# A change to a kernel

A Trainium2 kernel in raw Bass. Each change is traced through the code before it is run; then its result is given, and at the end why.

## The inputs

The reference program's inputs, by name, type and shape:

~~~text
x: float32 [16, 512, 128]
adj: float32 [512, 512]
L0_gnn_Wg0: float32 [128, 128]
L0_gnn_bg0: float32 [128]
L0_gnn_Wg1: float32 [128, 128]
L0_gnn_bg1: float32 [128]
L0_gnn_Wih: float32 [4, 512, 128]
L0_gnn_Whh: float32 [4, 512, 128]
L0_gnn_bih: float32 [4, 512]
L0_gnn_bhh: float32 [4, 512]
L1_gnn_W1: float32 [128, 128]
L1_gnn_b1: float32 [128]
L1_gnn_W2: float32 [128, 128]
L1_gnn_b2: float32 [128]
~~~

## The kernel

This version passes the check below. Parts that the changes do not touch are left out, as marked.

~~~python
from contextlib import ExitStack
import concourse.bass as bass
from concourse import mybir
ALU = mybir.AluOpType
ACT = mybir.ActivationFunctionType
F32 = mybir.dt.float32
U32 = mybir.dt.uint32
I32 = mybir.dt.int32
AX = mybir.AxisListType
P = 128
N = 512
NT = N // P
LS = 16
B = 16
D = 128
GROUPS = B // NT
LB = N // LS
SWEEPS = 36
STEPS = N - 2
DEFLATION_ROUNDS = 3
ROOT_STEPS = 10
LEVELS = [32, 64, 128, 256, 512]
NB = 16
def lstm_shape(p):
    nb = (1, 2, 2, 4)[p - 1]
    return nb, N // p, nb * (N // p), B // nb // 2
def first_live(k):
    return (k + 1) // 32 * 32
def folded(n):
    return P <= n < N
def job_counts():
    prods, asks, done, asked = {}, {}, 0, 0
    for lv, n in enumerate(LEVELS):
# ... lines 34 to 47 left out
PRODS, ASKS = job_counts()
def lstm_steps():
    return [(p, i, t) for p in range(1, 5) for i in range(lstm_shape(p)[3]) for t in range(p)]
STEPS_L = lstm_steps()
STEP_AT = {key: n for n, key in enumerate(STEPS_L)}
def inputs_ready(p, i):
    if p == 1:
        return 0
    last = (i + 1) * 2 * lstm_shape(p)[0] // (2 * lstm_shape(p - 1)[0]) - 1
    return 2 * (STEP_AT[p - 1, last, p - 2] + 1)
PE_SHARE = {"ax": 4.0, "h1": 2.0, "z": 2.0, "h2": 5.0}
GNN_WINDOWS = 12
def graph_order():
    order = [("ax", k) for k in range(NT)]
    for g in range(GROUPS):
        order += [("h1", 4 * g + j) for j in range(NT)]
        order += [("ax", 4 * g + 4 + j) for j in range(NT) if g + 1 < GROUPS]
        order += [(what, 4 * g + j) for what in ("z", "h2") for j in range(NT)]
    return order
# ... lines 67 to 79 left out
WINDOWS = windows()
def reflector_steps():
    low = range(NT - 1, 0, -1)
    steps = {lv: [] for lv in range(len(LEVELS))}
    steps[1] = [("gram", p) for p in range(NT)] + [("start", p) for p in range(NT)]
    for r in range(6):
        steps[2 if r < 3 else 3] += [("square", p) for p in range(NT)] + [("grow", p) for p in range(NT)]
    steps[3] += [("across", p) for p in range(NT)] + [("block", p) for p in range(NT)]
    for pb in low:
        steps[4] += [("front", pb)] + [("apply", pb, t) for t in range(pb, NT)]
    steps[4] += [("front", 0)] + [("finish", t) for t in range(NT)]
    steps[4] += [("flip", t) for t in range(NT)] + [("merge", t) for t in range(NT)]
    return steps
REFLECTORS = reflector_steps()
def copied_before(lv, n):
    steps = REFLECTORS[lv]
    if lv < 4:
        return max([i + 1 for i in range(n) if steps[i][1] == steps[n][1]], default=0)
    return max([i + 1 for i in range(n) if steps[i][0:1 + (steps[n][0] == "apply")] != steps[n][0:1 + (steps[n][0] == "apply")]], default=0)
R_BASE = {lv: sum(len(REFLECTORS[i]) for i in range(lv)) for lv in range(len(LEVELS) + 1)}
def program(nc, x, adj, wg0, bg0, wg1, bg1, wih, whh, bih, bhh, w1, b1, w2, b2, out):
    with ExitStack() as ctx:
        def sb(name, shape, dt=F32):
            return ctx.enter_context(nc.sbuf_tensor(name, shape, dt))
        def sem(name):
            return ctx.enter_context(nc.semaphore(name))
        bank = [ctx.enter_context(nc.psum_tensor(f"bank{i}", [P, N], F32)) for i in range(8)]
        lapw = sb("lapw", [P, NT, N + P]); lap = lapw[:, :, 0:N]; pan = lapw[:, :, N:].rearrange("p t (q j s) -> p t q j s", q=4, s=2)
        ident = sb("ident", [P, P]); pick = sb("pick", [P, 32])
        ones = sb("ones", [P, N])
# ... lines 110 to 112 left out
        pidxi = sb("pidxi", [P, 1], I32)
        fence = sb("fence", [P, 1])
        swap = sb("swap", [P, NT, NB, 2]); panx = sb("panx", [2 * NB, 2, N])
        pair = sb("pair", [P, N, 2]); vyrow = sb("vyrow", [P, N]); scrow = sb("scrow", [P, N]); gated = sb("gated", [P, 2]); inv = sb("inv", [P, 2])
        yz = sb("yz", [P, NT, 32 + 2 * NB]); tz = sb("tz", [P, NT, 1 + 2 * NB]); xn = sb("xn", [P, 4]); sq = sb("sq", [P, 2, NT])
        a1 = sb("a1", [P, NT]); ycol = sb("ycol", [P, NT]); pcol = sb("pcol", [P, NT])
        bm = sb("bm", [P, NT]); ats = sb("ats", [P, NT]); w0 = sb("w0", [P, NT]); jcol = sb("jcol", [P, 3, NT]); xp = sb("xp", [P, 2]); ts = sb("ts", [P, 8])
        tail = sb("tail", [P, N])
        vrow = sb("vrow", [P, N])
        shift = sb("shift", [P, 2])
        junk = sb("junk", [P, N])
        vcols = sb("vcols", [P, NT, N])
        diag_row = sb("diag_row", [P, N])
        off_row = sb("off_row", [P, N])
        tau_row = sb("tau_row", [P, N])
# ... lines 128 to 141 left out
        acols, gate_row = mix, vrow
# ... lines 143 to 150 left out
        ltm = sb("ltm", [P, NT, N]); onehot = sb("onehot", [P, NT, N])
# ... lines 152 to 163 left out
        dval = nc.dram_tensor("dval", (N,), F32, kind="Internal").ap()
# ... lines 165 to 175 left out
        wih_t = room[:, 4 * N:8 * N].rearrange("p (q n) -> p q n", q=4)
        whh_t = room[:, 0:4 * N].rearrange("p (q n) -> p q n", q=4)
        s_in = sem("s_in"); s_const = sem("s_const"); s_pool = sem("s_pool")
        dve_link = sem("dve_link")
        pre_ops = sem("pre_ops"); pre_prods = sem("pre_prods"); sqrt_in = sem("sqrt_in"); sqrt_out = sem("sqrt_out")
        a_ready = sem("a_ready"); norm_in = sem("norm_in"); tail_link = sem("tail_link"); tail_in = sem("tail_in"); tail_ps = sem("tail_ps"); v2_ready = sem("v2_ready"); edge_ready = sem("edge_ready"); p_ready = sem("p_ready"); w0_ready = sem("w0_ready"); norm_ps = sem("norm_ps"); norm_root = sem("norm_root"); rowz_ps = sem("rowz_ps")
        y_done = sem("y_done"); x_ready = sem("x_ready"); vy_ps = sem("vy_ps"); vy_saved = sem("vy_saved"); x2_ready = sem("x2_ready"); vp_ps = sem("vp_ps")
        w_ready = sem("w_ready"); w2_ready = sem("w2_ready"); panx_ps = sem("panx_ps"); panx_sb = sem("panx_sb"); update_ps = sem("update_ps"); updated = sem("updated")
        tri_link = sem("tri_link"); turns_done = sem("turns_done"); diag_in = sem("diag_in"); diag_ps = sem("diag_ps"); s_out = sem("s_out")
        block = ctx.enter_context(nc.Block())
        @block.sync
        def _(sp):
            sp.dma_start(lap, adj.rearrange("(t p) n -> p t n", p=P)).then_inc(s_in, 16)
# ... lines 189 to 218 left out
        def _(pool):
            pool.memset(ident[:], 0.0).then_inc(s_pool, 1)
            pool.memset(ones[:], 1.0).then_inc(s_const, 1)
            pool.iota(iotai[:], pattern=[[1, N]], base=0, channel_multiplier=0).then_inc(s_const, 1)
            pool.iota(pidxi[:], pattern=[[1, 1]], base=0, channel_multiplier=1).then_inc(s_const, 1)
# ... lines 224 to 227 left out
            def link(ins):
                n[0] += 1
                ins.then_inc(pool_link, 1)
                pool.wait_ge(pool_link, n[0])
# ... lines 232 to 237 left out
            linked = 0
            for k in range(STEPS):
                t0 = (k + 1) // P
                pool.wait_ge(a_ready, k + 1)
                if k:
                    pool.wait_ge(tail_ps, k)
                pool.tensor_tensor(sq[:, 0, t0:], acols[:, t0:, k], ltm[:, t0:, k + 1], ALU.mult).then_inc(tail_link, 1)
                linked += 1
                pool.wait_ge(tail_link, linked)
                if t0 == NT - 1:
                    pool.tensor_tensor(xn[:, 2:3], sq[:, 0, t0:], sq[:, 0, t0:], ALU.mult).then_inc(tail_in, 1)
                else:
                    pool.tensor_tensor(sq[:, 1, t0:], sq[:, 0, t0:], sq[:, 0, t0:], ALU.mult).then_inc(tail_link, 1)
                    linked += 1
                    for t in range(t0 + 1, NT - 1):
                        pool.wait_ge(tail_link, linked)
                        pool.tensor_tensor(sq[:, 1, t:t + 1], sq[:, 1, t:t + 1], sq[:, 1, t - 1:t], ALU.add).then_inc(tail_link, 1)
                        linked += 1
                    pool.wait_ge(tail_link, linked)
                    pool.tensor_tensor(xn[:, 2:3], sq[:, 1, NT - 1:], sq[:, 1, NT - 2:NT - 1], ALU.add).then_inc(tail_in, 1)
            pool.wait_ge(turns_done, 1)
            pool.tensor_copy(leaf_out, lz[:, :, ::-1].rearrange("l r j -> l j r")).then_inc(leaves_done, 1)
# ... lines 260 to 263 left out
            for p in range(NT):
                pool.wait_ge(refl_sb, R_BASE[1] + p + 1)
                pool.tensor_tensor(lap[:, p, P:2 * P], lap[:, p, 0:P], ltm[:, 0, 0:P], ALU.mult).then_inc(refl_low, 1)
        @block.scalar
        def _(act):
# ... lines 269 to 272 left out
            act.activation(sc[:, 0:1], degrow[:, 0:1], ACT.Sqrt)
            act.activation(disrow[:], degrow[:], ACT.Sqrt).then_inc(sqrt_out, 1)
            for i in range(2):
                for q in range(4):
                    act.wait_ge(wt_ps, 4 * i + q + 1)
                    act.activation((wih_t[:, q, :], whh_t[:, q, :])[i], bank[(2, 3, 5, 6)[q]][:], ACT.Copy).then_inc(wt_sb, 1)
            for k in range(STEPS):
                t0, j = (k + 1) // P, k % NB
                T = NT - t0
                act.wait_ge(norm_ps, k + 1)
                act.activation(ts[:, 0:1], bank[0][:, 0:1], ACT.Sqrt).then_inc(norm_root, 1)
                if k:
                    act.wait_ge(w_ready, k)
                    act.activation(swap[:, t0:, (k - 1) % NB, 1], pan[:, t0:, 0, (k - 1) % NB, 0], ACT.Copy).then_inc(w2_ready, 1)
                if j == 0 and k:
                    act.wait_ge(panx_ps, k // NB)
                    act.activation(panx[:, 0, t0 * P:], bank[1][0:2 * NB, t0 * P:], ACT.Copy)
                    act.activation(panx[:, 1, first_live(k):], bank[2][0:2 * NB, first_live(k):], ACT.Copy).then_inc(panx_sb, 1)
                    act.wait_ge(updated, k // NB)
                act.activation(tz[:, t0:, 0], lap[:, t0:, k + 1], ACT.Copy).then_inc(edge_ready, 1)
                act.wait_ge(x_ready, k + 1)
                act.activation(swap[:, t0:, j, 0], vcols[:, t0:, k], ACT.Copy)
                act.activation(pan[:, t0:, :, j, 1], vcols[:, t0:, k].unsqueeze(2).to_broadcast([P, T, 4]), ACT.Copy).then_inc(v2_ready, 1)
                act.wait_ge(p_ready, k + 1)
                act.activation(w0[:, t0:], pcol[:, t0:], ACT.Copy, scale=tau_row[:, k:k + 1]).then_inc(w0_ready, 1)
                act.wait_ge(a_ready, k + 2)
                act.activation(vyrow[:, k:k + 1], bank[3][:, 0:1], ACT.Copy).then_inc(vy_saved, 1)
            act.wait_ge(w_ready, STEPS)
            act.activation(swap[:, NT - 1:, (STEPS - 1) % NB, 1], pan[:, NT - 1:, 0, (STEPS - 1) % NB, 0], ACT.Copy).then_inc(w2_ready, 1)
            act.activation(tz[:, NT - 1:, 0], lap[:, NT - 1:, N - 1], ACT.Copy).then_inc(edge_ready, 1)
            def gnn(what, k):
# ... lines 304 to 331 left out
            def window(w):
                for job in WINDOWS[w]:
                    if isinstance(job, int):
                        lstm(job)
                    else:
                        gnn(*job)
            act.wait_ge(sums_ps, 1)
            act.activation(adj_sums[0:1, :], bank[0][0:1, :], ACT.Copy).then_inc(sums_sb, 1)
            for w in range(SWEEPS):
                act.wait_ge(root_in, 3 * w + 1)
                act.activation(lq[:, 14:16], lq[:, 12:14], ACT.Sqrt).then_inc(root_out, 1)
                act.wait_ge(root_in, 3 * w + 2)
                act.activation(bh[:, 1:2], bh[:, 0:1], ACT.Sqrt).then_inc(root_out, 1)
                if w < len(WINDOWS):
                    window(w)
                if w < len(WINDOWS) and isinstance(WINDOWS[w][-1], int):
                    act.activation(warm[:, 1:2], warm[:, 0:1], ACT.Sqrt)
                act.wait_ge(root_in, 3 * w + 3)
                act.activation(qr[:], qs[:], ACT.Sqrt).then_inc(root_out, 1)
            for w in range(SWEEPS, len(WINDOWS)):
                window(w)
            def first_norm(lv):
# ... lines 354 to 360 left out
                if lv == 1:
                    act.wait_ge(x1_link, 64)
                    act.activation(stat[:, 1, :], stat[:, 0, :], ACT.Copy, scale=-1.0 / D).then_inc(x1_link, 1)
                    act.wait_ge(x1_link, 65)
                    for n, (b, t, m) in enumerate(tiles):
                        if n >= NT:
                            act.wait_ge(x1_link, 65 + n - 3)
                        act.activation(vrow[:, t * D:(t + 1) * D], xs[:, b, t, :], ACT.Square, bias=m[:, 1, :], accum_out=m[:, 2, :]).then_inc(x1_link, 1)
                if lv == 2:
                    act.wait_ge(x1_link, 129)
                    act.activation(stat[:, 2, :], stat[:, 2, :], ACT.Copy, scale=1.0 / D, bias=1e-5).then_inc(x1_link, 1)
                    act.wait_ge(x1_link, 130)
                    act.activation(stat[:, 0, :], stat[:, 2, :], ACT.Sqrt).then_inc(var_root, 1)
# ... lines 374 to 406 left out
            def copy_vt(lv, n, job, dst):
                act.wait_ge(dc_prods, PRODS[lv, job])
                W = max(n, P)
                for t in range(NT):
                    g = t * P // W * W
                    m = act.activation(dst[:, t, g:g + W], bank[4 + t][:, 0:W], ACT.Copy)
                m.then_inc(vt_copied, 1)
            for lv, n in enumerate(LEVELS):
                F = N if n == N else n if folded(n) else NT * n
                copy_vt(lv, n, "turn1", vt2)
                act.wait_ge(dc_sqrt, lv * 2 + 1)
                act.activation(rows[:, 11, 1:1 + F], rows[:, 7, 1:1 + F], ACT.Sqrt).then_inc(dc_root, 1)
                copy_vt(lv, n, "turn2", vt)
                copy_vt(lv, n, "turn3", vt2)
                reflectors(lv)
                first_norm(lv)
                act.wait_ge(dc_sqrt, lv * 2 + 2)
                act.activation(cols[:, 31, :], cols[:, 30, :], ACT.Sqrt).then_inc(dc_root, 1)
                act.wait_ge(dc_prods, PRODS[lv, "nrm"])
                act.activation(cols[:, 31, :], bank[1][:, 36:40], ACT.Sqrt).then_inc(dc_root, 1)
                act.wait_ge(dc_prods, PRODS[lv, "turn4"])
                act.wait_ge(dc_scale, lv + 1)
                W = max(n, P)
# ... lines 430 to 436 left out
            def keep_q(g):
                for j in range(NT):
                    act.wait_ge(q_ps, 4 * g + j + 1)
                    act.activation(ga[:, j, :], bank[j][:], ACT.Copy).then_inc(q_sb, 1)
            keep_q(0)
            for g in range(GROUPS):
                for j in range(NT):
                    act.wait_ge(m_h, 4 * g + j + 1)
                    act.activation(lap[:, j, :], bank[4 + j][:], ACT.Relu, bias=b1col[:]).then_inc(m_hs, 1)
                if g:
                    act.wait_ge(var_ready, g + 1)
                    act.activation(stat[:, 1, 16 * g - 16:16 * g], stat[:, 0, 16 * g - 16:16 * g], ACT.Sqrt).then_inc(var_root, 1)
                if g + 1 < GROUPS:
                    keep_q(g + 1)
            act.wait_ge(var_ready, GROUPS + 1)
            act.activation(stat[:, 1, 48:64], stat[:, 0, 48:64], ACT.Sqrt).then_inc(var_root, 1)
        @block.tensor
        def _(pe):
# ... lines 455 to 480 left out
            m.then_inc(pre_prods, 1)
            def unit(k):
                return ident[:, (k + 1) % P:(k + 1) % P + 1].to_broadcast([P, 32])
            def everywhere(into, weights, column):
                for q in range(4):
                    m = pe.matmul(into[32 * q:32 * q + 32, :], weights, column, start=True, stop=True)
                return m
            for k in range(STEPS):
                t0, j = (k + 1) // P, k % NB
                T, c0 = NT - t0, t0 * P
                pe.wait_ge(norm_in, 2 * (k + 1))
                everywhere(bank[0][:, 0:2], ones[:, 0:32], xn[:, 0:2]).then_inc(norm_ps, 1)
                if k:
                    pe.wait_ge(w_ready, k)
                    pe.wait_ge(v2_ready, k)
                if j == 0 and k:
                    pe.wait_ge(w2_ready, k)
                    for t in range(t0, NT):
                        pe.transpose(bank[1][0:2 * NB, t * P:(t + 1) * P], lapw[:, t, N:N + 2 * NB], ident[:])
                        m = pe.transpose(bank[2][0:2 * NB, t * P:(t + 1) * P], swap[:, t, :, :].rearrange("p j s -> p (j s)"), ident[:])
                    m.then_inc(panx_ps, 1)
                    pe.wait_ge(panx_sb, k // NB)
                    for t in range(t0, NT):
                        pe.matmul(bank[4 + t][:, first_live(k):], panx[:, 0, t * P:(t + 1) * P], panx[:, 1, first_live(k):], start=True, stop=True).then_inc(update_ps, 1)
                    pe.wait_ge(updated, k // NB)
                for t in range(t0, NT):
                    strips = lapw[:, t, c0:].rearrange("p (u q i) -> p u q i", q=4, i=32)
                    for q in range(4):
                        m = pe.matmul(bank[1][32 * q:32 * q + 32, 0:(T + 1) * 32].rearrange("p (u i) -> p u i", i=32),
                                      acols[:, t, k:k + 1].to_broadcast([P, 32]), strips[:, :, q, :], start=(t == t0), stop=(t == NT - 1))
                m.then_inc(y_done, 1)
                if j:
                    everywhere(bank[2][:, 0:2 * j], unit(k), lapw[:, t0, N:N + 2 * j]).then_inc(rowz_ps, 1)
                if k:
                    pe.wait_ge(vy_saved, k)
                pe.wait_ge(tail_in, k + 1)
                everywhere(bank[4][:, 0:1], ones[:, 0:32], xn[:, 2:3]).then_inc(tail_ps, 1)
                pe.wait_ge(x_ready, k + 1)
                everywhere(bank[3][:, 0:1], ones[:, 0:32], xp[:, 0:1]).then_inc(vy_ps, 1)
                pe.wait_ge(x2_ready, k + 1)
                everywhere(bank[2][:, 4 * NB:4 * NB + 1], ones[:, 0:32], xp[:, 1:2]).then_inc(vp_ps, 1)
            j = STEPS % NB
            pe.wait_ge(w_ready, STEPS)
            pe.wait_ge(v2_ready, STEPS)
            everywhere(bank[2][:, 0:2 * j], unit(STEPS), lapw[:, NT - 1, N:N + 2 * j]).then_inc(rowz_ps, 1)
            pe.wait_ge(diag_in, 1)
            for t in range(NT):
# ... lines 528 to 595 left out
            def cell_of(into, *pairs):
                for i, (a, b) in enumerate(pairs):
                    m = pe.matmul(into, a, b, start=(i == 0), stop=(i == len(pairs) - 1))
                return m
# ... lines 600 to 648 left out
                def spread(seeds, into, job):
                    pe.wait_ge(dc_ops, ASKS[lv, job])
                    w = min(n, P)
                    for t in range(NT):
                        m = pe.matmul(into[:, t * w:(t + 1) * w], mask, seeds[:, t, 0:w], start=True, stop=True)
                    m.then_inc(dc_prods, 1)
                def fold(seeds, into, job):
                    if not folded(n):
                        return spread(seeds, into, job)
                    pe.wait_ge(dc_ops, ASKS[lv, job])
                    win = win128 if n == P else win256
                    top = P - every
                    for u in range(wt):
                        for g in range(groups):
                            m = pe.matmul(into[:, u * P:(u + 1) * P], win[:, top - g * every:top - g * every + P], seeds[:, g * wt + u, 0:P],
                                          start=(g == 0), stop=(g == groups - 1))
                    m.then_inc(dc_prods, 1)
                def move(job):
                    pe.wait_ge(dc_ops, ASKS[lv, job])
                    for mt in range(NT):
                        g = mt // wt * wt
                        for kt in range(g, g + wt):
                            m = pe.matmul(bank[1][:, 4 * mt:4 * mt + 4], ga[:, kt, (mt - g) * P:(mt - g + 1) * P], cols[:, 0:4, kt],
                                          start=(kt == g), stop=(kt == g + wt - 1))
                    m.then_inc(dc_prods, 1)
                def turn(by, src, at):
                    if at:
                        pe.wait_ge(vt_copied, at)
                    for mt in range(NT):
                        g = mt // wt * wt
                        for kt in range(g, g + wt):
                            m = pe.matmul(bank[4 + mt][:, 0:W], by[:, kt, (mt - g) * P:(mt - g + 1) * P], src[:, kt, g * P:g * P + W],
                                          start=(kt == g), stop=(kt == g + wt - 1))
                    m.then_inc(dc_prods, 1)
# ... lines 683 to 743 left out
            def to_spectrum(g):
                for j in range(NT):
                    if g:
                        pe.wait_ge(q_sb, 4 * (g - 1) + j + 1)
                    for t in range(NT):
                        m = pe.matmul(bank[j][:], xs[:, 4 * g + j, t, :], vt2[:, t, :], start=(t == 0), stop=(t == NT - 1))
                    m.then_inc(q_ps, 1)
# ... lines 751 to 770 left out
        def _(dve):
            V = nc.vector
            cnt = [0]
            def link(ins):
                cnt[0] += 1
                ins.then_inc(dve_link, 1)
                dve.wait_ge(dve_link, cnt[0])
# ... lines 778 to 832 left out
                m = V.tensor_scalar(onehot[:, t, :], iota[:], gidx[:, t:t + 1], None, ALU.is_equal)
            link(V.tensor_copy(pick[:], ident[:, 0:32]))
            for q in range(1, 4):
                link(V.tensor_tensor(pick[:], pick[:], ident[:, 32 * q:32 * q + 32], ALU.add))
            V.memset(lapw[:, :, N:], 0.0)
            V.memset(swap[:], 0.0)
            V.memset(pair[:], 0.0)
            link(V.memset(scrow[:], 0.0))
            steps = [0]
            def put(ins):
                steps[0] += 1
                ins.then_inc(tri_link, 1)
                return steps[0]
            def after(at):
                dve.wait_ge(tri_link, at)
            bcol_ = pole_gap
            V.tensor_copy(bcol_[:, :, 0], lap[:, :, 0])
            V.tensor_tensor(acols[:, :, 0], lap[:, :, 0], ltm[:, :, 0], ALU.mult).then_inc(a_ready, 1)
            def norms(k):
                t0, e = (k + 1) // P, (k + 1) % P
                a = acols[:, t0:, k]
                dve.wait_ge(a_ready, k + 1)
                V.tensor_tensor(xn[:, 1:2], acols[:, t0, k:k + 1], ident[:, e:e + 1], ALU.mult).then_inc(norm_in, 1)
                V.tensor_tensor_reduce(jcol[:, 0, t0:], a, a, 1.0, 1e-32, ALU.mult, ALU.add, xn[:, 0:1]).then_inc(norm_in, 1)
            norms(0)
            adds = 0
            rowz = 0
            def panel_rows(row, j, T):
                return row[:, 0:2 * j].unsqueeze(1).to_broadcast([P, T, 2 * j])
            def panel_cols(j, t0):
                return swap[:, t0:, 0:j, :].rearrange("p t j s -> p t (j s)")
            for k in range(STEPS):
                t0, j = (k + 1) // P, k % NB
                T, c0 = NT - t0, t0 * P
                v, a_ = vcols[:, t0:, k], acols[:, t0:, k]
                if j == 0 and k:
                    for t in range(t0, NT):
                        adds += 1
                        dve.wait_ge(update_ps, adds)
                        m = V.tensor_tensor(lap[:, t, first_live(k):], lap[:, t, first_live(k):], bank[4 + t][:, first_live(k):], ALU.add)
                    m.then_inc(updated, 1)
                dve.wait_ge(norm_root, k + 1)
                put(V.reciprocal(ts[:, 3:4], ts[:, 0:1]))
                a = put(V.tensor_scalar(ts[:, 1:2], bank[0][:, 1:2], 0.0, 0.5, ALU.is_ge, ALU.subtract))
                after(a)
                a = put(V.tensor_scalar(ts[:, 4:5], ts[:, 3:4], bank[0][:, 0:1], ts[:, 0:1], ALU.mult, ALU.add))
                after(a)
                a = put(V.tensor_tensor(pair[:, k, 0:1], ts[:, 4:5], ts[:, 1:2], ALU.mult))
                b = put(V.scalar_tensor_tensor(pair[:, k, 1:2], ts[:, 4:5], ts[:, 1:2], bank[0][:, 1:2], ALU.mult, ALU.add))
                after(a)
                vdone = put(V.scalar_tensor_tensor(v, onehot[:, t0:, k + 1], pair[:, k, 0:1], a_, ALU.mult, ALU.add))
                after(b)
                put(V.reciprocal(inv[:], pair[:, k, :]))
                dve.wait_ge(y_done, k + 1)
                a = put(V.tensor_tensor(yz[:, t0:, 0:32], bank[1][:, 0:T * 32].rearrange("p (t i) -> p t i", i=32),
                                        pick[:].unsqueeze(1).to_broadcast([P, T, 32]), ALU.mult))
                if j:
                    dve.wait_ge(w2_ready, k)
                    dve.wait_ge(v2_ready, k)
                    a = put(V.tensor_tensor(yz[:, t0:, 32:32 + 2 * j], panel_cols(j, t0), panel_rows(bank[1][:, T * 32:T * 32 + 32], j, T), ALU.mult))
                    rowz += 1
                    dve.wait_ge(rowz_ps, rowz)
                    c = put(V.tensor_tensor(tz[:, t0:, 1:1 + 2 * j], panel_cols(j, t0), panel_rows(bank[2], j, T), ALU.mult))
                after(a)
                y = put(V.tensor_reduce(ycol[:, t0:], yz[:, t0:, 0:32 + 2 * j], AX.X, ALU.add))
                if j:
                    after(c)
                dve.wait_ge(edge_ready, k + 1)
                a1done = put(V.tensor_reduce(a1[:, t0:], tz[:, t0:, 0:1 + 2 * j], AX.X, ALU.add))
                after(max(y, vdone))
                V.tensor_tensor_reduce(jcol[:, 1, t0:], v, ycol[:, t0:], 1.0, 0.0, ALU.mult, ALU.add, xp[:, 0:1]).then_inc(x_ready, 1)
                dve.wait_ge(tail_ps, k + 1)
                g = put(V.tensor_scalar(gate_row[:, k:k + 1], bank[4][:, 0:1], 1e-24, -1.0, ALU.is_gt, ALU.mult))
                after(a1done)
                if k:
                    dve.wait_ge(w0_ready, k)
                p = put(V.scalar_tensor_tensor(pcol[:, t0:], a1[:, t0:], pair[:, k, 0:1], ycol[:, t0:], ALU.mult, ALU.add))
                after(g)
                g = put(V.tensor_scalar(gated[:], inv[:], gate_row[:, k:k + 1], None, ALU.mult))
                after(g)
                V.tensor_tensor(tau_row[:, k:k + 1], gated[:, 0:1], gated[:, 1:2], ALU.mult).then_inc(p_ready, 1)
                b = put(V.scalar_tensor_tensor(bcol_[:, t0:, k + 1], pcol[:, t0:], gated[:, 0:1], a1[:, t0:], ALU.mult, ALU.add))
                dve.wait_ge(p_ready, k + 1)
                c = put(V.tensor_scalar(scrow[:, k:k + 1], tau_row[:, k:k + 1], gated[:, 0:1], -1.0, ALU.mult, ALU.mult))
                after(b)
                b = put(V.tensor_tensor(bm[:, t0:], bcol_[:, t0:, k + 1], ltm[:, t0:, k + 1], ALU.mult))
                after(c)
                c = put(V.scalar_tensor_tensor(ats[:, t0:], a_, scrow[:, k:k + 1], ltm[:, t0:, k + 1], ALU.mult, ALU.mult))
                V.tensor_tensor_reduce(jcol[:, 2, t0:], v, pcol[:, t0:], 0.5, 0.0, ALU.mult, ALU.add, xp[:, 1:2]).then_inc(x2_ready, 1)
                after(c)
                dve.wait_ge(vy_ps, k + 1)
                V.scalar_tensor_tensor(acols[:, t0:, k + 1], ats[:, t0:], bank[3][:, 0:1], bm[:, t0:], ALU.mult, ALU.add).then_inc(a_ready, 1)
                dve.wait_ge(norm_ps, k + 1)
                if k + 1 < STEPS:
                    norms(k + 1)
                dve.wait_ge(vp_ps, k + 1)
                a = put(V.tensor_scalar(ts[:, 6:7], bank[2][:, 4 * NB:4 * NB + 1], tau_row[:, k:k + 1], tau_row[:, k:k + 1], ALU.mult, ALU.mult))
                after(a)
                dve.wait_ge(w0_ready, k + 1)
                V.scalar_tensor_tensor(pan[:, t0:, :, j, 0], v.unsqueeze(2).to_broadcast([P, T, 4]), ts[:, 6:7], w0[:, t0:].unsqueeze(2).to_broadcast([P, T, 4]),
                                       ALU.mult, ALU.subtract).then_inc(w_ready, 1)
            j = STEPS % NB
            dve.wait_ge(rowz_ps, rowz + 1)
            dve.wait_ge(w2_ready, STEPS)
            dve.wait_ge(edge_ready, STEPS + 1)
            after(put(V.tensor_tensor(tz[:, NT - 1:, 1:1 + 2 * j], panel_cols(j, NT - 1), panel_rows(bank[2], j, 1), ALU.mult)))
            after(put(V.tensor_reduce(bcol_[:, NT - 1:, N - 1], tz[:, NT - 1:, 0:1 + 2 * j], AX.X, ALU.add)))
            dve.wait_ge(a_ready, STEPS + 1)
            for t in range(NT):
                V.tensor_tensor_reduce(junk[:, t * P:(t + 1) * P], bcol_[:, t, t * P:(t + 1) * P], ident[:], 1.0, 0.0, ALU.mult, ALU.add, c4[:, t:t + 1])
# ... lines 943 to 948 left out
            m.then_inc(diag_in, 1)
            dve.wait_ge(vy_saved, STEPS)
            after(put(V.tensor_tensor(tail[:, 0:STEPS], vyrow[:, 0:STEPS], scrow[:, 0:STEPS], ALU.mult)))
            after(put(V.tensor_tensor(tail[:, 0:STEPS], tail[:, 0:STEPS], pair[:, 0:STEPS, 1], ALU.mult)))
# ... lines 953 to 1035 left out
            M = LS - 1
            def mark(ins):
                cnt[0] += 1
                ins.then_inc(dve_link, 1)
                return cnt[0]
            def since(at):
                dve.wait_ge(dve_link, at)
            def L(i, n=1):
                return lq[:, i:i + n]
# ... lines 1045 to 1090 left out
            def rows_of(c):
                return c.unsqueeze(1).to_broadcast([LB, LS, c.shape[-1]])
            def square(q):
                return q.rearrange("l (r j) -> l r j", j=LS)
            def lstm_cell(n, h):
                p, i, t = STEPS_L[n]
                cs, g = slice(0, lstm_shape(p)[2]), gact[h]
                dve.wait_ge(gates_sb, 2 * n + h + 1)
                if t == 0:
                    V.tensor_tensor(cell[:, h, cs], g[:, 0, cs], g[:, 2, cs], ALU.mult).then_inc(cell_ready, 1)
                else:
                    V.tensor_tensor(part[:, h, cs], g[:, 0, cs], g[:, 2, cs], ALU.mult).then_inc(lstm_link, 1)
                    V.tensor_tensor(part2[:, h, cs], g[:, 1, cs], cell[:, h, cs], ALU.mult).then_inc(lstm_link, 1)
                    parts[0] += 2
                    dve.wait_ge(lstm_link, parts[0])
                    V.tensor_tensor(cell[:, h, cs], part[:, h, cs], part2[:, h, cs], ALU.add).then_inc(cell_ready, 1)
            def lstm_state(n, h):
                p, i, t = STEPS_L[n]
                nb, nw, cols_, its = lstm_shape(p)
                cs, g = slice(0, cols_), gact[h]
                dve.wait_ge(tanh_ready, 2 * n + h + 1)
                if t < p - 1:
                    V.tensor_tensor(state[:, h, cs], g[:, 3, cs], g[:, 2, cs], ALU.mult).then_inc(state_ready, 1)
                else:
                    b0 = i * 2 * nb + h * nb
                    V.tensor_tensor(hid[:, b0:b0 + nb, p - 1:p - 1 + (nw - 1) * p + 1:p], g[:, 3, cs].rearrange("p (b w) -> p b w", b=nb),
                                    g[:, 2, cs].rearrange("p (b w) -> p b w", b=nb), ALU.mult).then_inc(state_ready, 1)
# ... lines 1118 to 1292 left out
            def put(ins):
                cnt[0] += 1
                ins.then_inc(dve_link, 1)
                return cnt[0]
            def after(at):
                dve.wait_ge(dve_link, at)
            def ask(lv, job, ins):
                asked[0] += 1
                assert ASKS[lv, job] == asked[0], (lv, job)
                ins.then_inc(dc_ops, 1)
            def got(lv, job):
                dve.wait_ge(dc_prods, PRODS[lv, job])
            def C(i, t=None):
                return cols[:, i, :] if t is None else cols[:, i, t:t + 1]
            D_, Z_, LIVE, KEY, RHO, TOL = range(6)
            dve.wait_ge(rows_clear, 1)
            for lv, n in enumerate(LEVELS):
# ... lines 1310 to 1314 left out
                F = N if n == N else n if folded(n) else NT * n
                FT = NT * n if narrow else N
# ... lines 1317 to 1320 left out
                def mat(tile):
                    if flat:
                        return tile[:, 0, 0:NT * n].rearrange("p (a b j) -> p a b j", b=1, j=n)
                    return tile[:, :, 0:n].rearrange("p (a b) j -> p a b j", b=wt)
                def mat_t(tile, t):
                    return tile[:, 0, t * n:(t + 1) * n] if flat else tile[:, t, 0:n]
                def colb(i):
                    return C(i).rearrange("p (a b) -> p a b", b=wt).unsqueeze(3).to_broadcast([P, groups, wt, n])
                def rowb(row):
                    return row.rearrange("p (a j) -> p a j", j=n).unsqueeze(2).to_broadcast([P, groups, wt, n])
                def row_t(row, t):
                    return row[:, t // wt * n:t // wt * n + n]
                def Q(i, shift=0):
                    return rows[:, i, 1 + shift:1 + shift + F]
                def T(i):
                    return rows[:, i, 1:1 + FT]
                def seed(col, seeds):
                    w = min(n, P)
                    e = em[:, 0, :] if narrow else ident[:]
                    return V.tensor_tensor(seeds[:, :, 0:w], e.unsqueeze(1).to_broadcast([P, NT, w]), C(col).unsqueeze(2).to_broadcast([P, NT, w]), ALU.mult)
                def full(src, dst):
                    k = P // n
                    return V.tensor_tensor(dst[:, :, 0:P].rearrange("p t (k j) -> p t k j", j=n),
                                           src[:, 0, 0:NT * n].rearrange("p (t j) -> p t j", j=n).unsqueeze(2).to_broadcast([P, NT, k, n]),
                                           blk[:, lv, 0:P:n].unsqueeze(1).unsqueeze(3).to_broadcast([P, NT, k, n]), ALU.mult)
# ... lines 1346 to 1362 left out
                def sorted_in(job):
                    got(lv, job)
                    link(V.tensor_copy(cols[:, 0:4, :], bank[1][:, 0:16].rearrange("p (t c) -> p c t", c=4)))
# ... lines 1366 to 1549 left out
                def distances(origin, off, first):
                    if n > P:
                        for t in tiles:
                            m = V.tensor_scalar(mat_t(mix, t), row_t(T(2), t), C(origin, t), C(off, t), ALU.subtract, ALU.subtract)
                        after(put(m))
                        return
                    if first:
                        link(V.tensor_tensor(mat(pole_gap), rowb(T(2)), colb(origin), ALU.subtract))
                    link(V.tensor_tensor(mat(mix), mat(pole_gap), colb(off), ALU.subtract))
                def invert():
                    if n <= P:
                        link(V.reciprocal(mat(mix), mat(mix)))
                        return mix
                    lo, hi = slice(0, n // 2), slice(n // 2, n)
                    link(V.tensor_tensor(dif[:, :, lo], mix[:, :, lo], mix[:, :, hi], ALU.mult))
                    link(V.reciprocal(dif[:, :, lo], dif[:, :, lo]))
                    V.tensor_tensor(pole_gap[:, :, lo], dif[:, :, lo], mix[:, :, hi], ALU.mult)
                    link(V.tensor_tensor(pole_gap[:, :, hi], dif[:, :, lo], mix[:, :, lo], ALU.mult))
                    return pole_gap
# ... lines 1569 to 1711 left out
            def some(i, g, t):
                return stat[:, i, 16 * g + 4 * t:16 * g + 4 * t + 4]
            def wide_stat(i, g, t):
                return some(i, g, t).unsqueeze(2).to_broadcast([P, 4, D])
            def all_of(i, g):
                return stat[:, i, 16 * g:16 * g + 16]
            def deliver(g):
                dve.wait_ge(var_root, g + 2)
                link(V.reciprocal(all_of(3, g), all_of(1, g)))
                link(V.tensor_tensor(all_of(3, g), all_of(3, g), all_of(0, g), ALU.mult))
                link(V.tensor_tensor(all_of(3, g), all_of(3, g), all_of(1, g), ALU.add))
                link(V.tensor_scalar(all_of(3, g), all_of(3, g), 0.5, None, ALU.mult))
                link(V.reciprocal(all_of(3, g), all_of(3, g)))
                for t in range(NT):
                    r = xs[:, 4 * g:4 * g + 4, t, :]
                    V.tensor_tensor(r, r, wide_stat(3, g, t), ALU.mult).then_inc(b_done, 1)
# ... lines 1728 to 1748 left out
INPUTS = ['x', 'adj', 'L0_gnn_Wg0', 'L0_gnn_bg0', 'L0_gnn_Wg1', 'L0_gnn_bg1', 'L0_gnn_Wih', 'L0_gnn_Whh', 'L0_gnn_bih', 'L0_gnn_bhh',
          'L1_gnn_W1', 'L1_gnn_b1', 'L1_gnn_W2', 'L1_gnn_b2']
def kernel(**inputs):
# ... lines 1752 to 1756 left out
    for name in INPUTS:
        a = np.ascontiguousarray(inputs[name])
        arrays[f"in_{name}"] = a
        args.append(nc.dram_tensor(f"in_{name}", a.shape, mybir.dt.from_np(a.dtype), kind="ExternalInput").ap())
    args.append(nc.dram_tensor("out_x", (16, 512, 128), F32, kind="ExternalOutput").ap())
# ... lines 1762 to 1765 left out
~~~

## The check

Each version is built for the chip and then run in the instruction-level simulator with its race detector on. The run must end, and the outputs must be finite and agree with the reference within bounds. A version can fail by a data race, a semaphore race, a deadlock, NaN or inf, wrong values, a read of memory that it has not written, or a refusal by the build. The simulator fills memory that was never written with NaN and refuses most reads of bytes that still belong to an earlier tile.

## Change 1, to the kernel above

~~~diff
--- before.py
+++ after.py
@@ -21,9 +21,12 @@
 ROOT_STEPS = 10
 LEVELS = [32, 64, 128, 256, 512]
 NB = 16
+DOT_TILES = 1
 def lstm_shape(p):
     nb = (1, 2, 2, 4)[p - 1]
     return nb, N // p, nb * (N // p), B // nb // 2
+def dots(k):
+    return NT - (k + 1) // P <= DOT_TILES
 def first_live(k):
     return (k + 1) // 32 * 32
 def folded(n):
@@ -116,7 +119,7 @@
         pair = sb("pair", [P, N, 2]); vyrow = sb("vyrow", [P, N]); scrow = sb("scrow", [P, N]); gated = sb("gated", [P, 2]); inv = sb("inv", [P, 2])
         yz = sb("yz", [P, NT, 32 + 2 * NB]); tz = sb("tz", [P, NT, 1 + 2 * NB]); xn = sb("xn", [P, 4]); sq = sb("sq", [P, 2, NT])
         a1 = sb("a1", [P, NT]); ycol = sb("ycol", [P, NT]); pcol = sb("pcol", [P, NT])
-        bm = sb("bm", [P, NT]); ats = sb("ats", [P, NT]); w0 = sb("w0", [P, NT]); jcol = sb("jcol", [P, 3, NT]); xp = sb("xp", [P, 2]); ts = sb("ts", [P, 8])
+        bm = sb("bm", [P, NT]); ats = sb("ats", [P, NT]); w0 = sb("w0", [P, NT]); jcol = sb("jcol", [P, 3, NT]); xp = sb("xp", [P, 2]); tiny = sb("tiny", [P, 1]); ts = sb("ts", [P, 8])
         tail = sb("tail", [P, N])
         vrow = sb("vrow", [P, N])
         shift = sb("shift", [P, 2])
@@ -179,7 +182,7 @@
         dve_link = sem("dve_link")
         pre_ops = sem("pre_ops"); pre_prods = sem("pre_prods"); sqrt_in = sem("sqrt_in"); sqrt_out = sem("sqrt_out")
         a_ready = sem("a_ready"); norm_in = sem("norm_in"); tail_link = sem("tail_link"); tail_in = sem("tail_in"); tail_ps = sem("tail_ps"); v2_ready = sem("v2_ready"); edge_ready = sem("edge_ready"); p_ready = sem("p_ready"); w0_ready = sem("w0_ready"); norm_ps = sem("norm_ps"); norm_root = sem("norm_root"); rowz_ps = sem("rowz_ps")
-        y_done = sem("y_done"); x_ready = sem("x_ready"); vy_ps = sem("vy_ps"); vy_saved = sem("vy_saved"); x2_ready = sem("x2_ready"); vp_ps = sem("vp_ps")
+        y_done = sem("y_done"); alpha_ps = sem("alpha_ps"); x_ready = sem("x_ready"); vy_ps = sem("vy_ps"); vy_saved = sem("vy_saved"); x2_ready = sem("x2_ready"); vp_ps = sem("vp_ps")
         w_ready = sem("w_ready"); w2_ready = sem("w2_ready"); panx_ps = sem("panx_ps"); panx_sb = sem("panx_sb"); update_ps = sem("update_ps"); updated = sem("updated")
         tri_link = sem("tri_link"); turns_done = sem("turns_done"); diag_in = sem("diag_in"); diag_ps = sem("diag_ps"); s_out = sem("s_out")
         block = ctx.enter_context(nc.Block())
@@ -241,6 +244,9 @@
                 pool.wait_ge(a_ready, k + 1)
                 if k:
                     pool.wait_ge(tail_ps, k)
+                if dots(k):
+                    pool.tensor_tensor(sq[:, 0, t0:], acols[:, t0:, k], ltm[:, t0:, k + 1], ALU.mult).then_inc(tail_in, 1)
+                    continue
                 pool.tensor_tensor(sq[:, 0, t0:], acols[:, t0:, k], ltm[:, t0:, k + 1], ALU.mult).then_inc(tail_link, 1)
                 linked += 1
                 pool.wait_ge(tail_link, linked)
@@ -280,7 +286,10 @@
                 t0, j = (k + 1) // P, k % NB
                 T = NT - t0
                 act.wait_ge(norm_ps, k + 1)
-                act.activation(ts[:, 0:1], bank[0][:, 0:1], ACT.Sqrt).then_inc(norm_root, 1)
+                if dots(k):
+                    act.activation(ts[:, 0:1], bank[0][:, 0:1], ACT.Sqrt, bias=tiny[:]).then_inc(norm_root, 1)
+                else:
+                    act.activation(ts[:, 0:1], bank[0][:, 0:1], ACT.Sqrt).then_inc(norm_root, 1)
                 if k:
                     act.wait_ge(w_ready, k)
                     act.activation(swap[:, t0:, (k - 1) % NB, 1], pan[:, t0:, 0, (k - 1) % NB, 0], ACT.Copy).then_inc(w2_ready, 1)
@@ -294,6 +303,8 @@
                 act.activation(swap[:, t0:, j, 0], vcols[:, t0:, k], ACT.Copy)
                 act.activation(pan[:, t0:, :, j, 1], vcols[:, t0:, k].unsqueeze(2).to_broadcast([P, T, 4]), ACT.Copy).then_inc(v2_ready, 1)
                 act.wait_ge(p_ready, k + 1)
+                if dots(k):
+                    act.activation(ts[:, 7:8], tau_row[:, k:k + 1], ACT.Copy, scale=0.5)
                 act.activation(w0[:, t0:], pcol[:, t0:], ACT.Copy, scale=tau_row[:, k:k + 1]).then_inc(w0_ready, 1)
                 act.wait_ge(a_ready, k + 2)
                 act.activation(vyrow[:, k:k + 1], bank[3][:, 0:1], ACT.Copy).then_inc(vy_saved, 1)
@@ -485,11 +496,21 @@
                 for q in range(4):
                     m = pe.matmul(into[32 * q:32 * q + 32, :], weights, column, start=True, stop=True)
                 return m
+            def product(into, left, right):
+                for q in range(4):
+                    for t in range(T):
+                        m = pe.matmul(into[32 * q:32 * q + 32, :], left[:, t:t + 1].to_broadcast([P, 32]), right[:, t:t + 1], start=(t == 0), stop=(t == T - 1))
+                return m
             for k in range(STEPS):
                 t0, j = (k + 1) // P, k % NB
                 T, c0 = NT - t0, t0 * P
-                pe.wait_ge(norm_in, 2 * (k + 1))
-                everywhere(bank[0][:, 0:2], ones[:, 0:32], xn[:, 0:2]).then_inc(norm_ps, 1)
+                if dots(k):
+                    pe.wait_ge(a_ready, k + 1)
+                    product(bank[0][:, 0:1], acols[:, t0:, k], acols[:, t0:, k]).then_inc(norm_ps, 1)
+                    everywhere(bank[0][:, 1:2], unit(k), acols[:, t0, k:k + 1]).then_inc(alpha_ps, 1)
+                else:
+                    pe.wait_ge(norm_in, 2 * (k + 1))
+                    everywhere(bank[0][:, 0:2], ones[:, 0:32], xn[:, 0:2]).then_inc(norm_ps, 1)
                 if k:
                     pe.wait_ge(w_ready, k)
                     pe.wait_ge(v2_ready, k)
@@ -514,11 +535,18 @@
                 if k:
                     pe.wait_ge(vy_saved, k)
                 pe.wait_ge(tail_in, k + 1)
-                everywhere(bank[4][:, 0:1], ones[:, 0:32], xn[:, 2:3]).then_inc(tail_ps, 1)
-                pe.wait_ge(x_ready, k + 1)
-                everywhere(bank[3][:, 0:1], ones[:, 0:32], xp[:, 0:1]).then_inc(vy_ps, 1)
-                pe.wait_ge(x2_ready, k + 1)
-                everywhere(bank[2][:, 4 * NB:4 * NB + 1], ones[:, 0:32], xp[:, 1:2]).then_inc(vp_ps, 1)
+                if dots(k):
+                    product(bank[4][:, 0:1], sq[:, 0, t0:], sq[:, 0, t0:]).then_inc(tail_ps, 1)
+                    pe.wait_ge(x_ready, k + 1)
+                    product(bank[3][:, 0:1], vcols[:, t0:, k], ycol[:, t0:]).then_inc(vy_ps, 1)
+                    pe.wait_ge(x2_ready, k + 1)
+                    product(bank[2][:, 4 * NB:4 * NB + 1], vcols[:, t0:, k], pcol[:, t0:]).then_inc(vp_ps, 1)
+                else:
+                    everywhere(bank[4][:, 0:1], ones[:, 0:32], xn[:, 2:3]).then_inc(tail_ps, 1)
+                    pe.wait_ge(x_ready, k + 1)
+                    everywhere(bank[3][:, 0:1], ones[:, 0:32], xp[:, 0:1]).then_inc(vy_ps, 1)
+                    pe.wait_ge(x2_ready, k + 1)
+                    everywhere(bank[2][:, 4 * NB:4 * NB + 1], ones[:, 0:32], xp[:, 1:2]).then_inc(vp_ps, 1)
             j = STEPS % NB
             pe.wait_ge(w_ready, STEPS)
             pe.wait_ge(v2_ready, STEPS)
@@ -836,6 +864,7 @@
                 link(V.tensor_tensor(pick[:], pick[:], ident[:, 32 * q:32 * q + 32], ALU.add))
             V.memset(lapw[:, :, N:], 0.0)
             V.memset(swap[:], 0.0)
+            V.memset(tiny[:], 1e-30)
             V.memset(pair[:], 0.0)
             link(V.memset(scrow[:], 0.0))
             steps = [0]
@@ -856,7 +885,7 @@
                 V.tensor_tensor_reduce(jcol[:, 0, t0:], a, a, 1.0, 1e-32, ALU.mult, ALU.add, xn[:, 0:1]).then_inc(norm_in, 1)
             norms(0)
             adds = 0
-            rowz = 0
+            rowz = scalars = 0
             def panel_rows(row, j, T):
                 return row[:, 0:2 * j].unsqueeze(1).to_broadcast([P, T, 2 * j])
             def panel_cols(j, t0):
@@ -872,6 +901,9 @@
                         m = V.tensor_tensor(lap[:, t, first_live(k):], lap[:, t, first_live(k):], bank[4 + t][:, first_live(k):], ALU.add)
                     m.then_inc(updated, 1)
                 dve.wait_ge(norm_root, k + 1)
+                if dots(k):
+                    scalars += 1
+                    dve.wait_ge(alpha_ps, scalars)
                 put(V.reciprocal(ts[:, 3:4], ts[:, 0:1]))
                 a = put(V.tensor_scalar(ts[:, 1:2], bank[0][:, 1:2], 0.0, 0.5, ALU.is_ge, ALU.subtract))
                 after(a)
@@ -894,19 +926,27 @@
                     dve.wait_ge(rowz_ps, rowz)
                     c = put(V.tensor_tensor(tz[:, t0:, 1:1 + 2 * j], panel_cols(j, t0), panel_rows(bank[2], j, T), ALU.mult))
                 after(a)
-                y = put(V.tensor_reduce(ycol[:, t0:], yz[:, t0:, 0:32 + 2 * j], AX.X, ALU.add))
+                if dots(k):
+                    V.tensor_reduce(ycol[:, t0:], yz[:, t0:, 0:32 + 2 * j], AX.X, ALU.add).then_inc(x_ready, 1)
+                else:
+                    y = put(V.tensor_reduce(ycol[:, t0:], yz[:, t0:, 0:32 + 2 * j], AX.X, ALU.add))
                 if j:
                     after(c)
                 dve.wait_ge(edge_ready, k + 1)
                 a1done = put(V.tensor_reduce(a1[:, t0:], tz[:, t0:, 0:1 + 2 * j], AX.X, ALU.add))
-                after(max(y, vdone))
-                V.tensor_tensor_reduce(jcol[:, 1, t0:], v, ycol[:, t0:], 1.0, 0.0, ALU.mult, ALU.add, xp[:, 0:1]).then_inc(x_ready, 1)
+                if not dots(k):
+                    after(max(y, vdone))
+                    V.tensor_tensor_reduce(jcol[:, 1, t0:], v, ycol[:, t0:], 1.0, 0.0, ALU.mult, ALU.add, xp[:, 0:1]).then_inc(x_ready, 1)
                 dve.wait_ge(tail_ps, k + 1)
                 g = put(V.tensor_scalar(gate_row[:, k:k + 1], bank[4][:, 0:1], 1e-24, -1.0, ALU.is_gt, ALU.mult))
                 after(a1done)
                 if k:
                     dve.wait_ge(w0_ready, k)
-                p = put(V.scalar_tensor_tensor(pcol[:, t0:], a1[:, t0:], pair[:, k, 0:1], ycol[:, t0:], ALU.mult, ALU.add))
+                p = V.scalar_tensor_tensor(pcol[:, t0:], a1[:, t0:], pair[:, k, 0:1], ycol[:, t0:], ALU.mult, ALU.add)
+                if dots(k):
+                    p.then_inc(x2_ready, 1)
+                else:
+                    put(p)
                 after(g)
                 g = put(V.tensor_scalar(gated[:], inv[:], gate_row[:, k:k + 1], None, ALU.mult))
                 after(g)
@@ -918,17 +958,19 @@
                 b = put(V.tensor_tensor(bm[:, t0:], bcol_[:, t0:, k + 1], ltm[:, t0:, k + 1], ALU.mult))
                 after(c)
                 c = put(V.scalar_tensor_tensor(ats[:, t0:], a_, scrow[:, k:k + 1], ltm[:, t0:, k + 1], ALU.mult, ALU.mult))
-                V.tensor_tensor_reduce(jcol[:, 2, t0:], v, pcol[:, t0:], 0.5, 0.0, ALU.mult, ALU.add, xp[:, 1:2]).then_inc(x2_ready, 1)
+                if not dots(k):
+                    V.tensor_tensor_reduce(jcol[:, 2, t0:], v, pcol[:, t0:], 0.5, 0.0, ALU.mult, ALU.add, xp[:, 1:2]).then_inc(x2_ready, 1)
                 after(c)
                 dve.wait_ge(vy_ps, k + 1)
                 V.scalar_tensor_tensor(acols[:, t0:, k + 1], ats[:, t0:], bank[3][:, 0:1], bm[:, t0:], ALU.mult, ALU.add).then_inc(a_ready, 1)
                 dve.wait_ge(norm_ps, k + 1)
-                if k + 1 < STEPS:
+                if k + 1 < STEPS and not dots(k + 1):
                     norms(k + 1)
                 dve.wait_ge(vp_ps, k + 1)
-                a = put(V.tensor_scalar(ts[:, 6:7], bank[2][:, 4 * NB:4 * NB + 1], tau_row[:, k:k + 1], tau_row[:, k:k + 1], ALU.mult, ALU.mult))
+                dve.wait_ge(w0_ready, k + 1)
+                half = ts[:, 7:8] if dots(k) else tau_row[:, k:k + 1]
+                a = put(V.tensor_scalar(ts[:, 6:7], bank[2][:, 4 * NB:4 * NB + 1], tau_row[:, k:k + 1], half, ALU.mult, ALU.mult))
                 after(a)
-                dve.wait_ge(w0_ready, k + 1)
                 V.scalar_tensor_tensor(pan[:, t0:, :, j, 0], v.unsqueeze(2).to_broadcast([P, T, 4]), ts[:, 6:7], w0[:, t0:].unsqueeze(2).to_broadcast([P, T, 4]),
                                        ALU.mult, ALU.subtract).then_inc(w_ready, 1)
             j = STEPS % NB
~~~

### Trace

1. The diff, hunk by hunk.
 - Constants: `DOT_TILES = 1` and `dots(k)`, which is `NT - (k+1)//P <= 1`.
 - Buffers and semaphores: new SBUF `tiny` [P, 1] and new semaphore `alpha_ps`.
 - Pool: for dots steps one product goes into `sq[:, 0, t0:]`, counted on `tail_in`, then `continue`.
 - ACT: Sqrt of `bank[0][:, 0:1]` with `bias=tiny`, and a new write of `ts[:, 7:8]`.
 - PE: `product`; norm and alpha go separately into `bank[0]` columns 0 and 1; tail, vy and vp products go into banks 4, 3 and 2.
 - DVE setup: memset of `tiny`; counter `scalars`.
 - DVE step: wait on `alpha_ps`; the `ycol` reduce counts `x_ready`; `pcol` counts `x2_ready`; three `tensor_tensor_reduce` calls are skipped; `w0_ready` is waited earlier; `half` is chosen.

2. Range. `dots(k)` needs (k+1)//128 >= 3, so k = 383..509, which is 127 steps with t0 = 3 and T = 1. Step 382 has t0 = 2 and keeps the old path. In `product` T is the enclosing loop's variable, so t is 0 only and each of the four matmuls has start and stop true.

3. `norm_in`. Does a waiter miss increments? `norms(k+1)` runs only while `not dots(k + 1)`, so the last call is `norms(382)`, reaching 766. PE's last wait is 2*383 = 766. From step 383 PE waits `a_ready, k + 1`, which is 384 at k = 383; the initial increment plus steps 0..382 give 384. Counts agree.

4. Pool. At k = 383 it waits `a_ready` 384 and `tail_ps` 383, then writes `sq[:, 0, 3:]` and counts `tail_in` to 384, which PE awaits. PE now reads `sq` directly. Is it overwritten early? The next trip waits `tail_ps` 384, attached to the last matmul reading it. Old links are not needed, since one instruction remains. Closed.

5. `x_ready` now comes from the `ycol` reduce, while the wait `after(max(y, vdone))` is gone. Is `v` finished when PE and ACT read it? `vdone` is a put issued before the `yz` put, and `after(a)` waits for a later count before the reduce. So `v` is complete before `x_ready` rises. `y` is unbound only where `if not dots(k)` skips its use.

6. `ycol` no longer counts `tri_link`, yet `pcol` reads it. Is that a same-engine stale read? The `a1` reduce is issued after it and `after(a1done)` precedes `pcol`. The Trainium skill states that the VectorE queue is strict FIFO and that a semaphore or one intervening DVE op removes the stale read. Here both stand between. The kernel's `V.memset(swap[:], 0.0)`, covered only by the later `link` on `scrow`, has the same form. `bcol_` likewise reads `pcol` after `after(g)` on a later put.

7. Overwrites of `ycol` and `pcol`. PE now reads them in the vy and vp products. DVE waits `vy_ps, k + 1` and `vp_ps, k + 1` in the same step, before the next step's writes. ACT's read of `pcol` is covered by `w0_ready, k`. All are ordered.

8. `ts[:, 7:8]`. ACT writes half of tau after `p_ready`, then `w0` counts `w0_ready`. DVE waits `w0_ready, k + 1` before reading `half`. Does the earlier wait close a cycle? ACT reaches `w0` on `p_ready` alone, which precedes vp, so no. The arithmetic is vp * tau * tau/2, equal to the old 0.5 inside `xp`. Both pointer scalars are fp32 SBUF columns.

9. `tiny`. Written by DVE before `link(V.memset(scrow[:], 0.0))`, then `a_ready`, PE, `norm_ps`, ACT; it is initialised at first read. Old sum: 128 * 1e-32 = 1.28e-30; the new bias is 1e-30 under the root, so the reciprocal of `ts[:, 0:1]` is finite. With a zero column `pair` holds about 5e-16 in magnitude, whose reciprocal is also finite, and the 1e-24 gate zeroes tau. Values hold.

10. Banks 2, 3 and 4. Vp goes to `bank[2]` after `x2_ready`; the DVE read of `bank[2]` in `tz` ended before `a1done`, which precedes `pcol`. Vy goes to `bank[3]` after `vy_saved, k`, so ACT's previous read has ended. Tail goes to `bank[4]` after `w_ready, k`, later than the previous gate read. Each write is ordered against readers of the whole bank.

11. Bank 0. PE issues `product(bank[0][:, 0:1], ...).then_inc(norm_ps, 1)` and directly after it `everywhere(bank[0][:, 1:2], unit(k), ...).then_inc(alpha_ps, 1)`. ACT does `act.wait_ge(norm_ps, k + 1)` and reads `bank[0][:, 0:1]`. At k = 383 `norm_ps` reaches 384 on the product's fourth matmul. Is ACT's Sqrt held until the four alpha matmuls finish? ACT has no wait on `alpha_ps`; its only wait there is `norm_ps`. Is PE held until `norm_root`? PE has no wait between the two calls. So the alpha writes and the Sqrt read are unordered in both directions.

12. Do disjoint columns save step 11? The bytes differ, and `start=True` clears bits, not data, so column 0 keeps its value. But the Trainium skill's PSUM page says that a TensorE write and a ScalarE read in one bank and quadrant collide even at disjoint columns, and that colliding readers mostly get wrong data. Alpha writes quadrants 0..3 of `bank[0]` and ACT reads all 128 partitions of it. In the old code one `everywhere` wrote both columns before `norm_ps`, so this overlap is new.

13. DVE on bank 0. It waits `norm_root, k + 1` and then `alpha_ps, scalars` (1 at k = 383, 127 at k = 509), so its reads follow both ACT and PE. The next PE write to `bank[0]` needs `a_ready` of the next column, issued after those reads. Only the ACT/PE pair is open.

14. Operands of the new matmuls. `acols[:, t0:, k]` is [P, 1] at T = 1, its broadcast to 32 has the form already used for y, and outputs start at partitions 0, 32, 64 and 96. `unit(k)` at k = 383 selects `ident` column 0, hence row 384, as the old `xn[:, 1:2]` did. No build refusal is seen.

15. Weighing. Counts, values and SBUF orderings close. The one fault is at k = 383 and repeats on every dots step: alpha matmuls writing `bank[0]` while ACT may read it after `norm_ps`. It exists on every schedule as a missing order, and the two streams start nearly together. The forecast is a PSUM bank conflict reported as a data race; the remaining doubt is whether the detector judges by bank or by bytes, which are disjoint.

Verdict before the run: it fails with a data race (chance of passing: 27 in 100).

### Result

The version failed with a data race.

~~~text
PsumBankConflict: PSUM bank conflict (core 0): Activation READ(bank0) and the earlier PE WRITE(bank0) both use PSUM bank 0, partitions 0-31, and nothing orders them: the earlier instruction is PE instruction #12437 and engine Activation is only synchronized with PE instructions through #12436.
Prior Instruction I-27218 :  PE Matmult out=[dt.float32@bank0_set+1:[[512, 32], [1, 1]]] in=[dt.float32@hid_set+6015:[[8192, 128], [1, 1]], dt.float32@ident_set:[[128, 128], [0, 32]]] start_tensor_calc=True stop_tensor_calc=True tile_size=(128, 32) tile_position=(0, 0) 
Current Instruction I-8721 : ACT Activation wait:S[norm_ps]>=384 out=[dt.float32@ts_set:[[8, 128], [1, 1]]] in=[dt.float32@bank0_set:[[512, 128], [1, 1]], dt.float32@tiny_set:[[1, 128], [1, 1]], 1, 0] func=ActivationFunctionType.Sqrt  update:S[norm_root]++1
~~~

## Trying a fix

Steps 11 and 12 found this fault. The message shows it at k = 383: Activation's Sqrt, I-8721, released by norm_ps>=384, reaches only PE #12436, the product's last matmul. I-27218, PE #12437, is the first alpha matmul, writing bank0+1 in partitions 0-31.

~~~diff
--- before.py
+++ after.py
@@ -507,6 +507,6 @@
                 if dots(k):
                     pe.wait_ge(a_ready, k + 1)
+                    everywhere(bank[0][:, 1:2], unit(k), acols[:, t0, k:k + 1]).then_inc(alpha_ps, 1)
                     product(bank[0][:, 0:1], acols[:, t0:, k], acols[:, t0:, k]).then_inc(norm_ps, 1)
-                    everywhere(bank[0][:, 1:2], unit(k), acols[:, t0, k:k + 1]).then_inc(alpha_ps, 1)
                 else:
                     pe.wait_ge(norm_in, 2 * (k + 1))
~~~

With alpha first, `norm_ps` rises on the last write to bank 0, so the Sqrt follows all eight matmuls. The product's `start=True` clears bits only, so alpha's column keeps its value. No count changes, and `a_ready` still orders both writes after the previous step's readers. DVE's `alpha_ps` wait is met earlier and stays harmless. Banks 2, 3 and 4 recount as ordered; what remains is a value or a left-out line that the first stop hid. Chance of passing: 89 in 100.

The patched version passed the check.

The pass confirms that `norm_ps` on the later call orders the Sqrt after the alpha writes too; it tests no collision on silicon, since the patched version was not run on a chip. The patch cures the fault and keeps the whole change. It gives up only the overlap of the alpha matmuls with the Sqrt. DVE's `dve.wait_ge(alpha_ps, scalars)` is now redundant, as `norm_root` already implies it; no run tested its removal.

## Why change 1 failed

The rule that decides the case comes from the message and the Trainium skill's PSUM page: accesses by two engines are judged by bank and partitions, not by columns. Before the change, one `everywhere(bank[0][:, 0:2], ...)` wrote both columns ahead of `norm_ps`, so a single count covered every write to the bank.

A chip would be harmed if the two overlap: that page reports an error and mostly wrong read data for a TensorE write against a ScalarE read in one bank and quadrant, even at disjoint columns (this kernel on a chip: not run).

The trace in hindsight. Steps 11 and 12 decided it, and step 15 placed it correctly at k = 383. One word in step 5 is wrong: in a dots step `y` is not unbound but still holds the count from step 382; `if not dots(k)` skips its use, so nothing follows from it. Step 8's reason that `p_ready` precedes vp is also wrong: in a dots step `pcol` raises `x2_ready` before `p_ready` is counted, so PE's vp product may run first. Its conclusion holds, because DVE issues the instruction that counts `p_ready` before its waits on `vp_ps` and `w0_ready`, so no cycle closes. The doubt left in step 15, whether the detector judges by bank or by bytes, is settled: it names bank 0, partitions 0-31, although the columns differ. Step 13's claim that DVE's reads of bank 0 are ordered fits the patched version, which still reads both columns of `bank[0]` there and passes.

To carry over. When one PSUM write is split into two with separate semaphores, check that every access by another engine to the same bank and partitions is ordered against each of the two writes, after it or before it, even when the columns differ.
